# A change to a kernel

A Trainium2 kernel in Tile for eight cores. Each change is traced through the code before it is run; then its result is given, and at the end why.

## The inputs

From the reference program:

~~~python
kernel_name = 'mk_adj_resnorm_d4_adj_512_45ee3c'
~~~

The reference program's inputs, by name, type and shape, before any split over the cores:

~~~text
x: bfloat16 [2708, 512]
adj: bfloat16 [2708, 2708]
L0_gnn_W: bfloat16 [512, 512]
L0_gnn_b: bfloat16 [512]
L1_gnn_W: bfloat16 [512, 512]
L1_gnn_b: bfloat16 [512]
L2_gnn_W_stack: bfloat16 [2, 512, 1024]
L3_gnn_W: bfloat16 [8, 512, 64]
L3_gnn_b: bfloat16 [8, 64]
~~~

## The kernel

This version passes the check below.

~~~python
from concourse import bass, mybir
from concourse.replica_groups import get_cc_xor_peer_info
BF = mybir.dt.bfloat16
F32 = mybir.dt.float32
OP = mybir.AluOpType
ACT = mybir.ActivationFunctionType
AX = mybir.AxisListType
ET = mybir.EngineType
NN = 2708
D = 512
R8 = 8
Q = 113
QP = 114
QM = 112
NS = 7
NT = 3
NO = Q * NT
NP = NO * R8
GROUPS = [list(range(8))]
NK = NS * NT
NM = QM * NT * R8
NL = NN - NM
ROWS = "R p f -> S p R f"
def input_shard_spec():
    return {}
def kernel(tc, ins, outs):
    nc = tc.nc
    x_d, a_d = ins["x"], ins["adj"]
    out = outs[0]
    pid = nc.sync.partition_id()
    start = nc.s_assert_within(pid * 336, 0, 2352, skip_runtime_bounds_check_because="a core index is at most 7")
    last2 = nc.s_assert_within(
        (pid & 3) + NM + 16, 0, NN - 1, skip_runtime_bounds_check_because="a core index is at most 7")
    with (
        tc.sbuf_pool(name="sb", bufs=1) as sb,
        tc.psum_pool(name="ps", bufs=8) as ps,
        tc.manual_schedule(engines={ET.PE, ET.Pool, ET.DVE, ET.Activation, ET.SP}),
    ):
        uid = [0]
        def nm_(p):
            uid[0] += 1
            return "%s_%d" % (p, uid[0])
        def bank(shape, dt=F32):
            return ps.tile(shape, dt, tag="b", name=nm_("bk"))
        def S(shape, dt=BF, tag=None, name="t"):
            n = nm_(name)
            return sb.tile(shape, dt, tag=tag or n, name=n)
        def blk(b, n):
            return b[:, 0:n * QP].rearrange("p (a b) -> p a b", a=n)[:, :, 0:Q]
        tails = [S([128, D]) for _ in range(4)]
        nc.vector.memset(tails[0][:], 0.0)
        anat = [S([Q, NN], tag=tg) for tg in ("p0", "p1", "bigC0")]
        xtail = S([128, D])
        nc.gpsimd.memset(xtail[:], 0.0)
        xs = [S([128, NS, D], tag="bigA%d" % t) for t in range(NT)]
        xp = x_d[0:NM, :].rearrange("(p s) f -> p (s f)", s=NK)
        def tail_row(m, t):
            return m[bass.ds(last2, 1), :] if t == 2 else m[bass.ds(pid + (NM + 8 * t), 1), :]
        def load_a(rt):
            nc.sync.dma_start(
                out=anat[rt][0:QM, :],
                in_=a_d[bass.ds(start, 336), :].rearrange("(q t) c -> t q c", t=NT)[rt])
            nc.sync.dma_start(out=anat[rt][QM:Q, :], in_=tail_row(a_d, rt))
        def load_x(eng, j, s0=0, s1=NS):
            eng.dma_start(
                out=xs[j][:, s0:s1, :].rearrange("p s f -> p (s f)"),
                in_=xp[:, (NS * j + s0) * D:(NS * j + s1) * D])
        load_x(nc.scalar, 0, 0, 2)
        load_a(0)
        load_a(1)
        load_x(nc.sync, 0, 2, NS)
        load_a(2)
        load_x(nc.sync, 1, 0, 4)
        load_x(nc.sync, 1, 4, NS)
        wsl = S([64, 2, D])
        whsl, w1sl = S([128, D]), S([64, D])
        wst = ins["L2_gnn_W_stack"][:, :, :]
        nc.sync.dma_start(out=whsl[:], in_=wst.rearrange("l f e -> (l f) e")[bass.ds(pid * 128, 128), 0:D])
        nc.sync.dma_start(out=w1sl[:], in_=ins["L1_gnn_W"][bass.ds(pid * 64, 64), :])
        nc.sync.dma_start(
            out=wsl[:], in_=wst[:, bass.ds(pid * 64, 64), D:2 * D].rearrange("l f e -> f l e"))
        load_x(nc.sync, 2)
        for g in range(NT):
            nc.sync.dma_start(out=xtail[32 * g:32 * g + NL, :], in_=x_d[NM:NN, :])
        xown = S([Q, NT, D])
        nc.sync.dma_start(
            out=xown[0:QM, :, :], in_=x_d[bass.ds(start, 336), :].rearrange("(q t) f -> q t f", t=NT))
        for t in range(NT):
            nc.sync.dma_start(out=xown[QM:Q, t, :], in_=tail_row(x_d, t))
        w0 = S([128, 4, D])
        nc.sync.dma_start(out=w0[:], in_=ins["L0_gnn_W"][:, :].rearrange("(c p) o -> p c o", p=128))
        b0, b1, b3 = S([Q, D]), S([Q, D]), S([Q, D])
        nc.sync.dma_start(out=b0[:], in_=ins["L0_gnn_b"][:].partition_broadcast(Q))
        nc.sync.dma_start(out=b1[:], in_=ins["L1_gnn_b"][:].partition_broadcast(Q))
        wh = [S([128, 4, D]) for l in range(2)]
        w3 = S([128, 4, 8, 64])
        def late_loads():
            nc.gpsimd.memset(b3[0:1, 0:1], 0.0)
            nc.sync.dma_start(
                out=b3[:], in_=ins["L3_gnn_b"][:, :].rearrange("h e -> (h e)").partition_broadcast(Q))
            for l in range(2):
                nc.sync.dma_start(out=wh[l][:], in_=wst[l, :, 0:D].rearrange("(c p) o -> p c o", p=128))
            for h in range(8):
                nc.sync.dma_start(
                    out=w3[:, :, h, :], in_=ins["L3_gnn_W"][h, :, :].rearrange("(c p) e -> p c e", p=128))
        nc.scalar.preload_act_table_set("natural_log_exp_and_others")
        ident = S([128, 128])
        nc.gpsimd.memset(ident[:], 1.0)
        nc.gpsimd.affine_select(
            out=ident[:], in_=ident[:], compare_op=OP.is_equal, fill=0.0, base=0,
            pattern=[[-1, 128]], channel_multiplier=1,
        )
        eps = S([128, 2], F32)
        nc.gpsimd.memset(eps[:, 0:1], 1e-5)
        nc.gpsimd.memset(eps[:, 1:2], 1e-8)
        atail = S([128, NT, Q])
        nc.gpsimd.memset(atail[:], 0.0)
        atail3 = S([128, Q])
        nc.gpsimd.memset(atail3[:], 0.0)
        ptl = S([128, NT, Q])
        nc.gpsimd.memset(ptl[:], 0.0)
        ptl2 = S([64, Q])
        nc.gpsimd.memset(ptl2[:], 0.0)
        pt2 = [ptl2[0:32, :], ptl2[32:64, :]]
        for tl in tails[1:]:
            nc.gpsimd.memset(tl[:], 0.0)
        def warm(n):
            b = bank([128, 512])
            for i in range(n):
                nc.tensor.matmul(
                    b[:], lhsT=tails[0][:, 0:128], rhs=tails[0][:], start=(i == 0), stop=(i == n - 1),
                    skip_group_check=True)
        warm(10)
        at = [S([128, NS, NT, Q]) for t in range(NT)]
        deg, degm, dinv, rsum, dis, dg = (S([Q, NT], F32) for _ in range(6))
        diag = S([Q, NT, Q])
        at3 = [atail3[32 * rt:32 * rt + 32, :] for rt in range(NT)]
        junks = S([Q, 4, NP], tag="gt")
        def transpose_a(rt):
            av = anat[rt][:, 0:NM].rearrange("q (p s) -> q s p", s=NK)
            for t in range(NT):
                b = bank([128, 1024], BF)
                for s in range(NS):
                    nc.tensor.transpose(
                        b[:, s * QP:s * QP + Q], av[:, NT * s + t, :], ident[:Q, :Q])
                if t == 2:
                    nc.tensor.transpose(
                        b[:NL, NS * QP:NS * QP + Q], anat[rt][:, NM:NN], ident[:Q, :Q])
                    nc.vector.tensor_copy(atail[:NL, rt, :], b[:NL, NS * QP:NS * QP + Q])
                    nc.vector.tensor_copy(atail3[32 * rt:32 * rt + NL, :], b[:NL, NS * QP:NS * QP + Q])
                if t == 1:
                    nc.scalar.copy(at[t][:, :, rt, :], blk(b, NS))
                else:
                    nc.vector.tensor_copy(at[t][:, :, rt, :], blk(b, NS))
        def degrees(rt):
            c = slice(rt, rt + 1)
            nc.vector.tensor_scalar(
                out=junks[:, rt, 0:NN], in0=anat[rt][:], scalar1=0.0, scalar2=None,
                op0=OP.not_equal, op1=OP.add, accum_out=deg[:, c])
            nc.vector.tensor_scalar(out=degm[:, c], in0=deg[:, c], scalar1=1.0, scalar2=None, op0=OP.max)
            nc.vector.tensor_scalar(out=dg[:, c], in0=degm[:, c], scalar1=1.0, scalar2=None, op0=OP.add)
            nc.vector.tensor_scalar(
                out=diag[:, rt, :], in0=ident[:Q, :Q], scalar1=dg[:, c], scalar2=None, op0=OP.mult)
            nc.vector.reciprocal(dinv[:, c], degm[:, c])
            nc.scalar.activation(
                out=junks[:, 3, 0:NN], in_=anat[rt][:], func=ACT.Copy, accum_out=rsum[:, c])
        def agg(acc, rt, xk, xtl, ak, atl, ts, s0=0, s1=NS, first=False, last=False, fs=range(4)):
            for t in (ts if isinstance(ts, tuple) else (ts,)):
                for s in range(s0, s1) if t < NT else (0,):
                    for f in fs:
                        fsl = slice(f * 128, (f + 1) * 128)
                        lhsT = xk[t][:, s, fsl] if t < NT else xtl[:, fsl]
                        rhs = ak[t][:, s, rt, :] if t < NT else atl[:, rt, :]
                        two = isinstance(acc, list)
                        o = acc[f // 2][:, (f % 2) * Q:(f % 2) * Q + Q] if two else acc[:, f * Q:(f + 1) * Q]
                        nc.tensor.matmul(
                            o, lhsT=lhsT, rhs=rhs,
                            start=(first and s == 0 and (f % 2 == 0 if two else f == 0)),
                            stop=(last and (f % 2 == 1 if two else f == 3)), skip_group_check=True)
        def agg_tails(accs, xtl, atl, rts=range(NT), fresh=()):
            for f in range(4):
                for k, rt in enumerate(rts):
                    r = slice(32 * k, 32 * k + 32)
                    acc = accs[rt]
                    two = isinstance(acc, list)
                    o = acc[f // 2][:, (f % 2) * Q:(f % 2) * Q + Q] if two else acc[:, f * Q:(f + 1) * Q]
                    nc.tensor.matmul(
                        o, lhsT=xtl[r, f * 128:(f + 1) * 128], rhs=atl[k],
                        start=(rt in fresh and (f % 2 == 0 if two else f == 0)), stop=False,
                        skip_group_check=True, tile_position=(32 * k, 0))
        def evac(acc, rt):
            g = S([128, 4, Q], tag="aggT%d" % rt)
            nc.scalar.copy(g[:].rearrange("p a b -> p (a b)"), acc[:, 0:4 * Q])
            return g
        def agg_end(acc, rt, between, *args, dve=False, tail=True):
            g = S([128, 4, Q], tag="aggT%d" % rt)
            for h in range(2):
                agg(acc[h:h + 1] * 2, rt, *args, (NT - 1, NT) if tail else NT - 1, last=True, fs=(2 * h, 2 * h + 1))
                (nc.vector.tensor_copy if dve and h else nc.scalar.copy)(
                    g[:, 2 * h:2 * h + 2, :].rearrange("p a b -> p (a b)"), acc[h][:, 0:2 * Q])
                if h == dve:
                    between()
            return g
        def proj(g, w, p=None):
            fresh = p is None
            p = bank([Q, 512]) if fresh else p
            for f in range(4):
                rhs = w[:, f]
                o = p[:] if len(rhs.shape) == 2 else p[:].rearrange("q (r o) -> q r o", r=R8)
                nc.tensor.matmul(
                    o, lhsT=g[:, f, :], rhs=rhs, start=(fresh and f == 0), stop=(f == 3), skip_group_check=True)
            return p
        st = S([Q, NT, 6], F32)
        mv = S([Q, NT, 2], F32)
        rs = S([Q, NT], F32)
        def ln_stats(y, rt):
            nc.vector.bn_stats(out=st[:, rt, :], in_=y)
            nc.vector.bn_aggr(out=mv[:, rt, :], in_=st[:, rt, :])
        def rstd(rt):
            nc.scalar.activation(out=rs[:, rt:rt + 1], in_=mv[:, rt, 1:2], func=ACT.Ln, bias=eps[:Q, 0:1])
            nc.scalar.activation(out=rs[:, rt:rt + 1], in_=rs[:, rt:rt + 1], func=ACT.Exp, scale=-0.5)
        def norm(o, y, rt, sc=None, eng=None):
            (eng or nc.vector).tensor_scalar(
                out=o, in0=y, scalar1=mv[:, rt, 0:1],
                scalar2=(rs[:, rt:rt + 1] if sc is None else sc),
                op0=OP.subtract, op1=OP.mult)
        def ytile(rt):
            return S([Q, D], F32, tag="y%d" % rt)
        def res(which):
            return [S([Q, D], F32, tag="%s%d" % (which, rt)) for rt in range(NT)]
        def big(which):
            return [S([128, NS, D], tag="big%s%d" % (which, t)) for t in range(NT)]
        def bigT():
            return S([128, NT, R8, 4, Q], tag="gt")
        def xrow(rt):
            return S([Q, D], tag="xr%d" % rt)
        def make_xT(xr, rt):
            b = bank([128, 1024], BF)
            for f in range(4):
                nc.tensor.transpose(b[:, f * QP:f * QP + Q], xr[:, f * 128:(f + 1) * 128], ident[:Q, :Q])
            o = S([128, 4, Q], tag="xTo%d" % rt)
            nc.scalar.copy(o[:], blk(b, 4))
            return o
        def send_rows(cc, g, tl, xr, rt, sem, ng):
            n = cc.remote_dma_broadcast_einops(
                g[rt][:], xr[0:QM, :], remote_sem=sem, repeat="R (a s) f -> S (R a) s f", sizes=dict(a=16))
            for k in range(ng):
                n += cc.remote_dma_broadcast_einops(
                    tl[32 * k + rt * 8:32 * k + (rt + 1) * 8, :], xr[QM:Q, :], remote_sem=sem,
                    repeat="R p f -> S (R p) f")
            return n
        def share_row(cc, g, tl, xr, rt, sem, ng=1):
            n = send_rows(cc, g, tl, xr, rt, sem, ng)
            cc.wait_inc(sem, n, acquire=[g[rt][:]] + [
                tl[32 * k + rt * 8:32 * k + (rt + 1) * 8, :] for k in range(ng)])
        def send_T(cc, gT, xT, rt, sem):
            return cc.remote_dma_broadcast_einops(
                gT[:, rt, :, :, :].rearrange("p r f q -> p r (f q)"), xT[:].rearrange("p f q -> p (f q)"),
                remote_sem=sem, repeat=ROWS)
        a0 = (xs, xtail, at, atail)
        accs = {}
        def agg0(rt, j, s0=0, s1=NS, first=False):
            for s in range(s0, s1):
                k = NS * j + s
                for f in range(4):
                    nc.tensor.matmul(
                        accs[rt][:, f * Q:(f + 1) * Q], lhsT=xs[j][:, s, f * 128:(f + 1) * 128],
                        rhs=at[k % NT][:, k // NT, rt, :], start=(first and s == 0 and f == 0), stop=False,
                        skip_group_check=True)
        def fin0(rt):
            for f in range(4):
                nc.tensor.matmul(
                    accs[rt][:, f * Q:(f + 1) * Q], lhsT=xown[:, rt, f * 128:(f + 1) * 128],
                    rhs=diag[:, rt, :], start=False, stop=(f == 3), skip_group_check=True)
            return evac(accs[rt], rt)
        g1 = big("B")
        x1 = res("ra")
        sc1 = S([Q, NT], F32)
        mfull = S([128, 2, 4, R8, 64])
        whT = S([128, R8, D], tag="bigC1")
        w1g = S([128, R8, 256], tag="pT0")
        w1T = w1g[:].rearrange("p r (c o) -> p c r o", c=4)
        cm = tc.collective(replica_groups=GROUPS, shared_outs=[g[:] for g in g1] + [tails[0][:], mfull[:], whT[:], w1g[:]], sems=5)
        cc = cm.__enter__()
        inc = []
        ys = []
        ys = {}
        def post0(rt, p):
            y = ys[rt] = ytile(rt)
            nc.vector.scalar_tensor_tensor(
                out=y[:], in0=p[:], scalar=dinv[:, rt:rt + 1], in1=b0[:], op0=OP.mult, op1=OP.add)
            nc.vector.scalar_tensor_tensor(
                out=y[:], in0=y[:], scalar=0.0, in1=xown[:, rt, :], op0=OP.max, op1=OP.add)
            ln_stats(y[:], rt)
        def post0b(rt):
            rstd(rt)
            nc.vector.tensor_tensor(out=sc1[:, rt:rt + 1], in0=rs[:, rt:rt + 1], in1=dis[:, rt:rt + 1], op=OP.mult)
            xr = xrow(rt)
            norm(xr[:], ys[rt][:], rt, sc1[:, rt:rt + 1])
            share_row(cc, g1, tails[0], xr, rt, cc.sems[rt], NT)
        transpose_a(0)
        accs[0] = bank([128, 512])
        agg0(0, 0, 0, 1, first=True)
        transpose_a(1)
        agg0(0, 0, 1, NS)
        degrees(0)
        accs[1] = bank([128, 512])
        agg0(1, 0, 0, 4, first=True)
        transpose_a(2)
        degrees(1)
        degrees(2)
        nc.scalar.activation(out=dis[:], in_=rsum[:], func=ACT.Ln, bias=eps[:Q, 1:2])
        nc.scalar.activation(out=dis[:], in_=dis[:], func=ACT.Exp, scale=-0.5)
        agg0(1, 0, 4, NS)
        accs[2] = bank([128, 512])
        agg0(2, 0, first=True)
        pay, wsT = S([128, 768]), S([128, 2, 4, 64])
        b = bank([128, 1024], BF)
        for c in range(4):
            nc.tensor.transpose(b[:, 128 * c:128 * c + 128], whsl[:, 128 * c:128 * c + 128], ident[:])
        for c in range(4):
            nc.tensor.transpose(
                b[:, 512 + 64 * c:576 + 64 * c], w1sl[:, 128 * c:128 * c + 128], ident[:64, :64])
        nc.scalar.copy(pay[:], b[:, 0:768])
        b = bank([128, 1024], BF)
        for l in range(2):
            for e in range(4):
                nc.tensor.transpose(
                    b[:, (4 * l + e) * 64:(4 * l + e) * 64 + 64], wsl[:, l, e * 128:(e + 1) * 128], ident[:64, :64])
        nc.scalar.copy(wsT[:].rearrange("p l e o -> p (l e o)"), b[:, 0:512])
        incw = cc.remote_dma_broadcast_einops(whT[:], pay[:, 0:512], remote_sem=cc.sems[4], repeat=ROWS)
        incw += cc.remote_dma_broadcast_einops(w1g[:], pay[:, 512:768], remote_sem=cc.sems[4], repeat=ROWS)
        cc.wait_inc(cc.sems[4], incw, acquire=[whT[:], w1g[:]])
        agg0(0, 1)
        agg0(1, 1)
        agg0(0, 2)
        agg_tails(accs, xtail, at3)
        e0 = fin0(0)
        agg0(1, 2, 0, 4)
        post0(0, proj(e0, w0))
        agg0(1, 2, 4, NS)
        e1 = fin0(1)
        post0b(0)
        agg0(2, 1, 0, 4)
        post0(1, proj(e1, w0))
        agg0(2, 1, 4, NS)
        msl = S([128, 2, 4, 64])
        agg0(2, 2)
        e2 = fin0(2)
        post0b(1)
        for l in range(2):
            b = bank([128, 512])
            for f in range(4):
                for e in range(4):
                    nc.tensor.matmul(
                        b[:, f * 64:(f + 1) * 64], lhsT=whT[:, 4 * l + f, e * 128:(e + 1) * 128], rhs=wsT[:, l, e, :],
                        start=(f == 0 and e == 0), stop=(f == 3 and e == 3), skip_group_check=True)
            nc.scalar.copy(msl[:, l, :, :].rearrange("p a b -> p (a b)"), b[:, 0:256])
        post0(2, proj(e2, w0))
        post0b(2)
        incm = cc.remote_dma_broadcast_einops(
            mfull[:].rearrange("p l f r o -> p (l f) r o"), msl[:].rearrange("p l f o -> p (l f) o"),
            remote_sem=cc.sems[3], repeat="R p b o -> S p b R o")
        cc.wait_inc(cc.sems[3], incm, acquire=[mfull[:]])
        late_loads()
        cm.__exit__(None, None, None)
        for rt in range(NT):
            norm(x1[rt][:], ys[rt][:], rt, eng=nc.gpsimd)
            nc.gpsimd.tensor_tensor(out=x1[rt][:], in0=x1[rt][:], in1=b1[:], op=OP.add)
        def conv(args, w, post, postb, mid=lambda i: None, end=None):
            acc = [bank([128, 512]) for _ in range(2)]
            acc.append([bank([128, 512]) for _ in range(2)])
            for rt in range(NT):
                agg(acc[rt], rt, *args, 0, first=True)
            agg(acc[0], 0, *args, 1)
            agg(acc[1], 1, *args, 1)
            agg_tails(acc, args[1], at3)
            agg(acc[0], 0, *args, 2, last=True)
            e = evac(acc[0], 0)
            agg(acc[1], 1, *args, 2, 0, 4)
            post(0, proj(e, w))
            agg(acc[1], 1, *args, 2, 4, NS, last=True)
            e = evac(acc[1], 1)
            postb(0)
            agg(acc[2], 2, *args, 1, 0, 4)
            post(1, proj(e, w))
            agg(acc[2], 2, *args, 1, 4, NS)
            mid(0)
            e = agg_end(acc[2], 2, lambda: postb(1), *args, tail=False)
            if end is not None:
                end(e)
                return
            mid(1)
            post(2, proj(e, w))
            mid(2)
            postb(2)
        def qproj(l, xT, rt):
            q = S([128, 4, Q], tag="qT%d" % rt)
            b = bank([128, 512])
            for o in range(4):
                for f in range(4):
                    nc.tensor.matmul(
                        b[:, o * Q:(o + 1) * Q],
                        lhsT=mfull[:, l, f, 2 * o:2 * o + 2, :].rearrange("p r o -> p (r o)"), rhs=xT[:, f, :],
                        start=(f == 0 and o == 0), stop=(f == 3 and o == 3), skip_group_check=True)
            nc.scalar.copy(q[:].rearrange("p a b -> p (a b)"), b[:, 0:4 * Q])
            return q
        g2, g2T = big("C"), bigT()
        x2 = res("rb")
        xTo, qT, xrs, ys, inc, incT = {}, {}, {}, {}, [], []
        cm = tc.collective(
            replica_groups=GROUPS, shared_outs=[g[:] for g in g2] + [g2T[:]] + [tails[1][:]], sems=2 * NT)
        cc = cm.__enter__()
        def post1(rt, p):
            y = ys[rt] = ytile(rt)
            nc.vector.scalar_tensor_tensor(
                out=y[:], in0=p[:], scalar=dis[:, rt:rt + 1], in1=x1[rt][:], op0=OP.mult, op1=OP.add)
            ln_stats(y[:], rt)
        def post1b(rt):
            rstd(rt)
            xrs[rt] = xrow(rt)
            norm(xrs[rt][:], ys[rt][:], rt)
        def share_T(rt):
            xTo[rt] = make_xT(xrs[rt], rt)
            n = send_T(cc, gT_next, xTo[rt], rt, cc.sems[rt])
            cc.wait_inc(cc.sems[rt], n, acquire=[gT_next[:, rt, :, :, :]])
        gT_next = g2T
        def mid1(i):
            if i > 0:
                qT[i - 1] = qproj(0, xTo[i - 1], i - 1)
            if i < 2:
                share_T(i)
            if i == 1:
                share_row(cc, g2, tails[1], xrs[0], 0, cc.sems[NT], 2)
        conv((g1, tails[0], at, atail), w1T, post1, post1b, mid1)
        def late1(k):
            if k == 1:
                share_T(2)
                return
            qT[2] = qproj(0, xTo[2], 2)
            for rt in range(1, NT):
                share_row(cc, g2, tails[1], xrs[rt], rt, cc.sems[NT + rt], 2)
            cm.__exit__(None, None, None)
            for rt in range(NT):
                norm(x2[rt][:], ys[rt][:], rt, eng=nc.gpsimd)
        def gat(g, tl, gT, qT, w, p2tag, post, postb, late, mid=lambda i: None):
            pT = [S([128, NS, NT, Q], tag="pT%d" % t) for t in range(NT)]
            rinv = S([Q, NT], F32)
            nb = [S([Q, 10], F32, tag="nb%d" % rt) for rt in range(NT)]
            s6 = [S([Q, NT, 2], F32, tag="s6_%d" % rt) for rt in range(NT)]
            sw = [S([Q, NT, 2], F32, tag="sw_%d" % rt) for rt in range(NT)]
            cf = [S([Q, NT], F32, tag="cf%d" % rt) for rt in range(NT)]
            ps_ = [S([Q, NP], tag=tg) for tg in ("p0", "p1", p2tag)]
            parts = {}
            def scores(rt, t):
                bs = parts[rt, t] = []
                for h in range(2):
                    b = bank([Q, 512])
                    n = 4 - h
                    last = t == NT - 1 and h == 1
                    for f in range(4):
                        rhs = gT[:, t, :, f, 0:QM].rearrange("p r (a s) -> p s r a", a=16)[:, 4 * h:4 * h + n]
                        nc.tensor.matmul(
                            b[:, 0:128 * n].rearrange("p (s r a) -> p s r a", s=n, a=16), lhsT=qT[rt][:, f, :],
                            rhs=rhs, start=(f == 0), stop=(f == 3 and not last), skip_group_check=True)
                    if last:
                        for f in range(4):
                            nc.tensor.matmul(
                                b[:, 384:408].rearrange("p (t r) -> p t r", t=NT), lhsT=qT[rt][:, f, :],
                                rhs=gT[:, :, :, f, QM], start=False, stop=(f == 3), skip_group_check=True)
                        nc.vector.memset(b[:, 404:408], -1e30)
                    w_ = (408 if last else 384) if h else 512
                    k = 3 * t + 1 + h
                    nc.vector.tensor_reduce(
                        out=nb[rt][:, k:k + 1], in_=b[:, 0:w_], axis=AX.X, op=OP.max, negate=True)
                    bs.append((b, w_))
                lo = 3 * t if t else 1
                nm = nb[rt][:, 3 * t + 3:3 * t + 4]
                nc.vector.tensor_reduce(out=nm, in_=nb[rt][:, lo:3 * t + 3], axis=AX.X, op=OP.min)
            def exps(rt, t):
                bs = parts.pop((rt, t))
                nm = nb[rt][:, 3 * t + 3:3 * t + 4]
                if t == NT - 1:
                    nc.scalar.activation(
                        out=cf[rt][:], in_=nb[rt][:, 3:10:3], func=ACT.Exp, scale=-1.0, bias=nm)
                    for u in range(NT - 1):
                        pv = ps_[rt][:, 896 * u:896 * u + 896]
                        nc.vector.tensor_scalar(
                            out=pv, in0=pv, scalar1=cf[rt][:, u:u + 1], scalar2=None, op0=OP.mult)
                for h in range(2):
                    b, w_ = bs[h]
                    c0 = 896 * t + 512 * h
                    nc.scalar.activation(
                        out=ps_[rt][:, c0:c0 + w_], in_=b[:, 0:w_], func=ACT.Exp,
                        bias=nm, accum_out=s6[rt][:, t, h:h + 1])
            def sums(rt):
                nc.vector.tensor_tensor(
                    out=sw[rt][:], in0=s6[rt][:], in1=cf[rt][:].unsqueeze(2).to_broadcast([Q, NT, 2]), op=OP.mult)
                nc.vector.tensor_reduce(out=rinv[:, rt:rt + 1], in_=sw[rt][:], axis=AX.XY, op=OP.add)
                nc.vector.reciprocal(rinv[:, rt:rt + 1], rinv[:, rt:rt + 1])
            def ptrans(rt):
                p = ps_[rt]
                for t in range(NT):
                    b = bank([128, 1024], BF)
                    for s in range(NS):
                        nc.tensor.transpose(
                            b[:, s * QP:s * QP + Q], p[:, 896 * t + 128 * s:896 * t + 128 * s + 128], ident[:Q, :Q])
                    if t == NT - 1:
                        nc.tensor.transpose(b[:24, NS * QP:NS * QP + Q], p[:, 2688:2712], ident[:Q, :Q])
                    nc.vector.tensor_tensor(
                        out=pT[t][:, :, rt, :], in0=blk(b, NS), in1=at[t][:, :, rt, :], op=OP.mult)
                    if t == NT - 1:
                        nc.vector.tensor_tensor(
                            out=ptl[:24, rt, :] if rt == 0 else ptl2[32 * rt - 32:32 * rt - 8, :], in0=b[:24, NS * QP:NS * QP + Q], in1=atail[:24, rt, :], op=OP.mult)
            args = (g, tl, pT, ptl)
            for k, (rt, t) in enumerate(((0, 0), (1, 0), (0, 1), (1, 1), (2, 0), (0, 2), (1, 2), (2, 1))):
                scores(rt, t)
                if k == 1 or k == 2:
                    late(k)
                exps(rt, t)
            ptrans(0)
            scores(2, 2)
            exps(2, 2)
            ptrans(1)
            acc = bank([128, 512])
            for t in range(NT):
                agg(acc, 0, *args, t, first=(t == 0))
            agg(acc, 0, *args, NT, last=True)
            e = evac(acc, 0)
            ptrans(2)
            for rt in range(NT):
                sums(rt)
            post(0, proj(e, w), rinv)
            acc = bank([128, 512])
            acc2 = [bank([128, 512]) for _ in range(2)]
            agg(acc, 1, *args, 0, first=True)
            postb(0)
            agg(acc, 1, *args, 1)
            mid(0)
            agg_tails({1: acc, 2: acc2}, tl, pt2, rts=(1, 2), fresh=(2,))
            agg(acc, 1, *args, 2, last=True)
            e = evac(acc, 1)
            acc = acc2
            agg(acc, 2, *args, 0)
            post(1, proj(e, w), rinv)
            agg(acc, 2, *args, 1)
            mid(1)
            e = agg_end(acc, 2, lambda: postb(1), *args, dve=True, tail=False)
            mid(2)
            post(2, proj(e, w), rinv)
            postb(2)
        g3 = big("A")
        qT2 = {}
        cm2 = [None]
        def post2(rt, p, rinv):
            y = ytile(rt)
            nc.vector.scalar_tensor_tensor(
                out=y[:], in0=p[:], scalar=rinv[:, rt:rt + 1], in1=x2[rt][:], op0=OP.mult, op1=OP.add)
            xrs[rt] = S([Q, D], tag="xz%d" % rt)
            nc.vector.scalar_tensor_tensor(
                out=xrs[rt][:], in0=y[:], scalar=0.01, in1=y[:], op0=OP.mult, op1=OP.max)
        def mid2(i):
            nonlocal cc, gT_next
            if i == 0:
                gT_next = bigT()
                cm2[0] = tc.collective(
                    replica_groups=GROUPS, shared_outs=[g[:] for g in g3] + [gT_next[:]] + [tails[2][:]], sems=2 * NT)
                cc = cm2[0].__enter__()
            if i > 0:
                qT2[i - 1] = qproj(1, xTo[i - 1], i - 1)
            if i < 2:
                share_T(i)
                share_row(cc, g3, tails[2], xrs[i], i, cc.sems[NT + i], 2)
        gat(g2, tails[1], g2T, qT, wh[0], "bigB0", post2, lambda rt: None, late1, mid2)
        qT2[1] = qproj(1, xTo[1], 1)
        def late2(k):
            if k == 1:
                share_T(2)
                return
            share_row(cc, g3, tails[2], xrs[2], 2, cc.sems[NT + 2], 2)
            qT2[2] = qproj(1, xTo[2], 2)
            cm2[0].__exit__(None, None, None)
        x3 = [S([Q, D], tag="ra%d" % rt) for rt in range(NT)]
        ys3 = {}
        state = {}
        z1 = dict(xrs)
        def post3(rt, p, rinv):
            y = ys3[rt] = ytile(rt)
            nc.vector.scalar_tensor_tensor(
                out=y[:], in0=p[:], scalar=rinv[:, rt:rt + 1], in1=z1[rt][:], op0=OP.mult, op1=OP.add)
            nc.vector.scalar_tensor_tensor(
                out=y[:], in0=y[:], scalar=0.01, in1=y[:], op0=OP.mult, op1=OP.max)
            nc.vector.tensor_tensor(out=y[:], in0=y[:], in1=x2[rt][:], op=OP.add)
            ln_stats(y[:], rt)
        def post3b(rt):
            if rt == 0:
                state["g4"] = big("B")
                state["cm"] = tc.collective(
                    replica_groups=GROUPS, shared_outs=[g[:] for g in state["g4"]] + [tails[3][:]], sems=NT)
                state["cc"] = state["cm"].__enter__()
            c, g4 = state["cc"], state["g4"]
            rstd(rt)
            xr = xrow(rt)
            norm(xr[:], ys3[rt][:], rt)
            share_row(c, g4, tails[3], xr, rt, c.sems[rt], NT)
        gat(g3, tails[2], gT_next, qT2, wh[1], "bigC0", post3, post3b, late2)
        state["cm"].__exit__(None, None, None)
        for rt in range(NT):
            norm(ys3[rt][:], ys3[rt][:], rt, eng=nc.gpsimd)
            nc.gpsimd.tensor_tensor(out=x3[rt][:], in0=ys3[rt][:], in1=b3[:], op=OP.add)
        g5 = [S([Q, R8, D], tag="bigC%d" % t) for t in range(NT)]
        cm5 = tc.collective(replica_groups=GROUPS, shared_outs=[g[:] for g in g5], sems=NT)
        cc = cm5.__enter__()
        w3f = w3[:].rearrange("p c h e -> p c (h e)")
        def post4(rt, p):
            y = ys[rt] = ytile(rt)
            nc.vector.tensor_tensor(out=y[:], in0=p[:], in1=x3[rt][:], op=OP.add)
            ln_stats(y[:], rt)
        def post4b(rt):
            rstd(rt)
            xrs[rt] = xrow(rt)
            norm(xrs[rt][:], ys[rt][:], rt)
        def end4(e):
            rt = NT - 1
            halves = [slice(0, 256), slice(256, 512)]
            p = [bank([Q, 512]) for _ in halves]
            st2, nmr = S([Q, 2, 6], F32), S([Q, 1], F32)
            for h, c in enumerate(halves):
                nc.tensor.matmul(
                    p[h][:, 0:256], lhsT=ident[:Q, :Q], rhs=x3[rt][:, c], start=True, stop=False,
                    skip_group_check=True)
            for h, c in enumerate(halves):
                for f in range(4):
                    nc.tensor.matmul(
                        p[h][:, 0:256], lhsT=e[:, f, :], rhs=w3f[:, f, c], start=False, stop=(f == 3),
                        skip_group_check=True)
                nc.vector.bn_stats(out=st2[:, h, :], in_=p[h][:, 0:256])
            nc.vector.bn_aggr(out=mv[:, rt, :], in_=st2[:])
            rstd(rt)
            nc.vector.scalar_tensor_tensor(
                out=nmr[:], in0=mv[:, rt, 0:1], scalar=-1.0, in1=rs[:, rt:rt + 1], op0=OP.mult, op1=OP.mult)
            xrs[rt] = xrow(rt)
            norm(xrs[rt][:, halves[0]], p[0][:, 0:256], rt)
            nc.scalar.activation(
                out=xrs[rt][:, halves[1]], in_=p[1][:, 0:256], func=ACT.Identity, bias=nmr[:],
                scale=rs[:, rt:rt + 1])
        conv((state["g4"], tails[3], at, atail), w3f, post4, post4b, end=end4)
        for arm in tc.SwitchCoreId([ET.Pool, ET.SP]):
            lg = arm.logical
            if lg % 8:
                to = get_cc_xor_peer_info(lg, lg % 8, node_id_4=arm.node_id_4)
                for t in range(NT):
                    cc.remote_dma(
                        g5[t][:, lg % 8, :], xrs[t][:], remote_sem=cc.sems[t], pid=to.peer_pid,
                        routing_id=to.peer_routing_id, dma_engine_mask=to.peer_dma_mask)
            else:
                n = sum(
                    bin(get_cc_xor_peer_info(lg + r, r, node_id_4=arm.node_id_4).peer_dma_mask).count("1")
                    for r in range(1, R8))
                cc.wait_entry_barrier(synchronizes=[g[:] for g in g5])
                for t in range(NT):
                    cc.wait_inc(cc.sems[t], n, acquire=[g5[t][:]])
                for t in range(NT):
                    om = out[0:NM, :].rearrange("(r q t) f -> t q r f", r=R8, t=NT)[t]
                    n = min(R8, NL - R8 * t)
                    ot = out[NM + R8 * t:NM + R8 * t + n, :].unsqueeze(0)
                    nc.sync.dma_start(out=om[:, 0, :], in_=xrs[t][0:QM, :])
                    nc.sync.dma_start(out=ot[:, 0, :], in_=xrs[t][QM:Q, :])
                    nc.sync.dma_start(out=om[:, 1:, :], in_=g5[t][0:QM, 1:, :])
                    nc.sync.dma_start(out=ot[:, 1:, :], in_=g5[t][QM:Q, 1:n, :])
        cm5.__exit__(None, None, None)
~~~

## The check

Each version is built for the chip and then run in the instruction-level simulator with its race detector on. The run must end, and the outputs must be finite and agree with the reference within bounds. A version can fail by a data race, a semaphore race, a deadlock, NaN or inf, wrong values, a read of memory that it has not written, or a refusal by the build. The simulator fills memory that was never written with NaN and refuses most reads of bytes that still belong to an earlier tile. Tile gives a tile its slot at its first write; tiles of one tag take their slots in the order in which the code first writes them, while other ready work may be reordered; a deadlock over slots is found when the kernel is built.

## Change 1, to the kernel above

~~~diff
--- before.py
+++ after.py
@@ -57,9 +57,10 @@
         def tail_row(m, t):
             return m[bass.ds(last2, 1), :] if t == 2 else m[bass.ds(pid + (NM + 8 * t), 1), :]
         def load_a(rt):
-            nc.sync.dma_start(
-                out=anat[rt][0:QM, :],
-                in_=a_d[bass.ds(start, 336), :].rearrange("(q t) c -> t q c", t=NT)[rt])
+            for q0, q1 in ((0, 64), (64, QM)) if rt == 0 else ((0, QM),):
+                nc.sync.dma_start(
+                    out=anat[rt][q0:q1, :],
+                    in_=a_d[bass.ds(start, 336), :].rearrange("(q t) c -> t q c", t=NT)[rt][q0:q1])
             nc.sync.dma_start(out=anat[rt][QM:Q, :], in_=tail_row(a_d, rt))
         def load_x(eng, j, s0=0, s1=NS):
             eng.dma_start(
@@ -130,7 +131,7 @@
                 nc.tensor.matmul(
                     b[:], lhsT=tails[0][:, 0:128], rhs=tails[0][:], start=(i == 0), stop=(i == n - 1),
                     skip_group_check=True)
-        warm(10)
+        warm(8)
         at = [S([128, NS, NT, Q]) for t in range(NT)]
         deg, degm, dinv, rsum, dis, dg = (S([Q, NT], F32) for _ in range(6))
         diag = S([Q, NT, Q])
@@ -138,14 +139,20 @@
         junks = S([Q, 4, NP], tag="gt")
         def transpose_a(rt):
             av = anat[rt][:, 0:NM].rearrange("q (p s) -> q s p", s=NK)
+            parts = ((0, 64), (64, Q)) if rt == 0 else ((0, Q),)
+            bs = [bank([128, 1024], BF) for _ in range(NT)]
+            for q0, q1 in parts:
+                for t in range(NT):
+                    b = bs[t]
+                    for s in range(NS):
+                        nc.tensor.transpose(
+                            b[:, s * QP + q0:s * QP + q1], av[q0:q1, NT * s + t, :], ident[q0:q1, q0:q1])
+                    if t == 2:
+                        nc.tensor.transpose(
+                            b[:NL, NS * QP + q0:NS * QP + q1], anat[rt][q0:q1, NM:NN], ident[q0:q1, q0:q1])
             for t in range(NT):
-                b = bank([128, 1024], BF)
-                for s in range(NS):
-                    nc.tensor.transpose(
-                        b[:, s * QP:s * QP + Q], av[:, NT * s + t, :], ident[:Q, :Q])
+                b = bs[t]
                 if t == 2:
-                    nc.tensor.transpose(
-                        b[:NL, NS * QP:NS * QP + Q], anat[rt][:, NM:NN], ident[:Q, :Q])
                     nc.vector.tensor_copy(atail[:NL, rt, :], b[:NL, NS * QP:NS * QP + Q])
                     nc.vector.tensor_copy(atail3[32 * rt:32 * rt + NL, :], b[:NL, NS * QP:NS * QP + Q])
                 if t == 1:
@@ -300,9 +307,9 @@
             share_row(cc, g1, tails[0], xr, rt, cc.sems[rt], NT)
         transpose_a(0)
         accs[0] = bank([128, 512])
-        agg0(0, 0, 0, 1, first=True)
+        agg0(0, 0, 0, 2, first=True)
         transpose_a(1)
-        agg0(0, 0, 1, NS)
+        agg0(0, 0, 2, NS)
         degrees(0)
         accs[1] = bank([128, 512])
         agg0(1, 0, 0, 4, first=True)
~~~

### Trace

1. Hunks, in order.
   - `load_a`: for rt 0 the 112-row load becomes two SP DMAs, rows 0:64 and 64:112 of tag "p0".
   - `warm(10)` becomes `warm(8)`: one PSUM tile of tag "b".
   - `transpose_a`: three tag "b" tiles are made at once. For rt 0 every transpose splits into rows 0:64 and 64:113, writing columns `s*QP+q0 : s*QP+q1`. The evacuation loop follows all transposes.
   - `agg0(0, 0, 0, 1)` and `agg0(0, 0, 1, NS)` become 0..2 and 2..NS.

2. Load. `a_d[...].rearrange("(q t) c -> t q c", t=NT)[rt]` has shape [112, 2708]. Slices [0:64] and [64:112] give 64 and 48 rows, matching `anat[rt][q0:q1, :]`. Row 112 still comes from the `QM:Q` load. The union is rows 0..112, each written once, so `degrees(0)`, which reads `anat[rt][:]`, finds all bytes written. For rt 1 and 2 the loop has one trip, (0, 112), as before. The Trainium skill's engine-count rule gives 16 engines for both 64 and 48 rows, and completion is still tracked for each DMA by Tile. Nothing is lost here.

3. Warm. `start=(i == 0), stop=(i == n - 1)` with n=8 is still one group. The tile is never read and its slot is released after trip 7. This closes.

4. Slots. Does holding three banks at a time exhaust `bufs=8`? First writes run in this order: warm, three for rt 0, accs[0], three for rt 1. That is eight. accs[1] is next and needs the warm slot or an rt 0 slot. Warm's slot is freed by PE work already past. The rt 0 tiles are freed by the copies in `transpose_a(0)`, which depend on rt 0 transposes. The three rt 2 tiles and accs[2] then reuse slots freed by copies of rt 0 and rt 1. No copy depends on a later bank, so no cycle forms.

5. Evacuation order on each engine. DVE takes t=0, then atail, atail3 and t=2. ScalarE takes t=1. For rt 0 all 44 transposes come before the copies, and `agg0(0, 0, 0, 2)` comes after them on PE. Trip k=0 reads `at[0][:, 0, 0, :]`; trip k=1 reads `at[1][:, 0, 0, :]`, which `nc.scalar.copy(at[t][:, :, rt, :], blk(b, NS))` writes earlier. Are `xs[0]` slices 0 and 1 loaded? `load_x(nc.scalar, 0, 0, 2)` covers both. The later call covers s=2..6, so each s is added once, and `first and s == 0 and f == 0` fires once. The accumulation is unchanged.

6. Transpose shapes. First part: in [64, 128], identity [64, 64], out [128, 64]. Second part: in `av[64:113, ...]` is [49, 128], `ident[64:113, 64:113]` is a 49×49 identity, out [128, 49] at columns s*114+64 to s*114+112. The tail puts 20 partitions at 798+64 to 798+112 = 910, below 1024. Both SBUF operands start at partition 64, a permitted row position.

7. Odd count. The Trainium skill's PSUM page says a 2-byte transpose writes pairs and an odd last slot zeroes its partner. Second part: the start s*114+64 is even, 49 elements end at slot s*114+112, and its partner is s*114+113, the pad. `blk` reads 0:Q only. First part: 64 elements, even count and even start, no spill into slot 64. For s=6 the pad is slot 797, and the tail begins at 798. No wanted element is zeroed.

8. Bits. A 2-byte transpose clears the bank's bits, not the data, and it never accumulates. The part 0 columns therefore survive the part 1 writes, and the values would be right.

9. Row tiles. Which part of the array does each half use? K=64 from partition 0 uses rows 0..63. K=49 from partition 64 uses rows 64..112. These are disjoint row tiles of one tiling mode, where the old K=113 transposes spanned the whole array. Both halves write `b = bs[t]`, the same bank, over all four quadrants for s=0..6 and quadrant 0 for the tail.
   Issue order: bs[0] part 0 (7), bs[1] part 0 (7), bs[2] part 0 (8), then bs[0] part 1 (7), bs[1] part 1 (7), bs[2] part 1 (8).

10. What orders part 0 against part 1 in one bank? The Trainium skill's PSUM page says two TensorE writes from different row tiles may not reach one bank together, that software must synchronise them, and that an overlap raises a collision. Tile gives two TensorE instructions queue order only, and its exception names exactly this case, two row tiles into one bank. No explicit dependency appears in `transpose_a`. The only waits that part 1 brings are on the DMAs of rows 64:113, which say nothing about completion of part 0. No full-array matmul stands between the halves; all 22 part 0 transposes are row tile 0 and all part 1 ones are row tile 64.

11. Distance as a defence. Between the last part 0 write of bs[0] and its first part 1 write lie 15 transposes. For bs[2] the gap is 14. At roughly 25 to 55 ns each, that exceeds a single matmul's latency, and the TensorE page says matmuls start and end in program order. So an actual overlap in time is unlikely; the absence of an ordering edge remains. A check by time would see nothing, while a check by ordering would see two unordered writers of one bank.

12. Does the passing code mix row tiles in a bank? `agg_tails` gives row position 32*k only to `accs[rt]` of that k, so each bank sees one small row tile; its other writers, such as `agg0`, are 128-row matmuls overlapping every row group. The `w1sl` transposes use rows 0:64 after 128-row ones in the same bank, and those overlap in rows. `wsl` uses rows 0:64 only. The change is thus the first place where disjoint row tiles share a bank.

13. Weighing. Loads, slots, pairing, coverage and accumulation all close. The one open fault is the pair of row tiles, rows 0:64 and 64:113, writing the same `bs[t]` bank with only queue order between them. It is met in `transpose_a(0)`, before anything else of note. The counterweight is the 14-transpose distance and the in-order finish of matmuls, which would let a check by time pass. The forecast is a PSUM bank conflict reported between TensorE writes, with a pass as the main alternative.

Verdict before the run: it fails with a data race (chance of passing: 42 in 100).

### Result

The version failed with a data race.

~~~text
concourse.bass_interp.WorkerRaceCondition: Worker process crashed during simulation: 1 (exit code 1), 2 (exit code 1), 3 (exit code 1), 4 (exit code 1), 5 (exit code 1), 6 (exit code 1), 7 (exit code 1), 8 (exit code 1)
Worker 1 raised bass_rust.PsumBankConflict: PSUM bank conflict (core 0): PE WRITE(bk_54_207) and the earlier PE WRITE(bk_54_207) both use PSUM bank 7, partitions 0-31, and nothing orders them: the earlier instruction is PE instruction #30 and engine PE is only synchronized with PE instructions through #0. PSUM collision: two Tensor Engine matmuls from different row tiles (stationary operands at SBUF partitions 0 and 64, tiling mode 64x128) write the same PSUM bank quadrant (partitions 0-127 and 0-127) without ordering. The PE array runs different row tiles of one tiling mode concurrently; on t [cut]
Prior Instruction I-216 :  PE Matmult out=[dt.bfloat16@bk_54_207_set+684:[[1024, 128], [1, 64]]] in=[dt.bfloat16@t_23_154_set:[[128, 64], [1, 64]], dt.bfloat16@t_5_109_set+18:[[2708, 64], [21, 128]]] start_tensor_calc=True stop_tensor_calc=True is_transpose=True tile_size=(64, 128) tile_position=(0, 0) ldweights=False  layer=timed_kernel
Current Instruction I-232 :  PE Matmult out=[dt.bfloat16@bk_54_207_set+64:[[1024, 128], [1, 49]]] in=[dt.bfloat16@t_23_154_set+8256:[[128, 49], [1, 49]], dt.bfloat16@t_5_109_set+173312:[[2708, 49], [21, 128]]] start_tensor_calc=True stop_tensor_calc=True is_transpose=True tile_size=(64, 128) tile_position=(64, 0) ldweights=False  layer=timed_kernel
Prior Instruction Traceback:
File "kernel.py", line 308, in kernel
transpose_a(0)
File "kernel.py", line 148, in transpose_a
nc.tensor.transpose(
~~~

## Trying a fix

Steps 9 and 10 found this fault: the conflict in bk_54_207, bank 7, pairs I-216 (offset 684 = 6*114, rows 0:64) with I-232 (offset 64, rows 64:113). Each row half needs its own PSUM tile, which keeps the split load and split transposes.

~~~diff
--- before.py
+++ after.py
@@ -141,8 +141,7 @@
             av = anat[rt][:, 0:NM].rearrange("q (p s) -> q s p", s=NK)
             parts = ((0, 64), (64, Q)) if rt == 0 else ((0, Q),)
-            bs = [bank([128, 1024], BF) for _ in range(NT)]
             for q0, q1 in parts:
                 for t in range(NT):
-                    b = bs[t]
+                    b = bank([128, 1024], BF)
                     for s in range(NS):
                         nc.tensor.transpose(
@@ -151,13 +150,12 @@
                         nc.tensor.transpose(
                             b[:NL, NS * QP + q0:NS * QP + q1], anat[rt][q0:q1, NM:NN], ident[q0:q1, q0:q1])
-            for t in range(NT):
-                b = bs[t]
-                if t == 2:
-                    nc.vector.tensor_copy(atail[:NL, rt, :], b[:NL, NS * QP:NS * QP + Q])
-                    nc.vector.tensor_copy(atail3[32 * rt:32 * rt + NL, :], b[:NL, NS * QP:NS * QP + Q])
-                if t == 1:
-                    nc.scalar.copy(at[t][:, :, rt, :], blk(b, NS))
-                else:
-                    nc.vector.tensor_copy(at[t][:, :, rt, :], blk(b, NS))
+                        nc.vector.tensor_copy(
+                            atail[:NL, rt, q0:q1], b[:NL, NS * QP + q0:NS * QP + q1])
+                        nc.vector.tensor_copy(
+                            atail3[32 * rt:32 * rt + NL, q0:q1], b[:NL, NS * QP + q0:NS * QP + q1])
+                    if t == 1:
+                        nc.scalar.copy(at[t][:, :, rt, q0:q1], blk(b, NS)[:, :, q0:q1])
+                    else:
+                        nc.vector.tensor_copy(at[t][:, :, rt, q0:q1], blk(b, NS)[:, :, q0:q1])
         def degrees(rt):
             c = slice(rt, rt + 1)
~~~

Every bank now sees one row tile until its copy has read it, and the copies cover columns 0:64 and 64:113 without reading the pad. Warm, six halves and accs[0] fill the eight slots; later tiles wait only for copies that depend on nothing later, so no cycle forms. The remaining risk is a second fault behind the first, such as the 20-partition tail transpose of rows 64:113, which the failed run never reached. Chance of passing: 86 in 100.

The patched version passed the check.

The pass confirms that one PSUM tile per row half closes the conflict and that the values agree; the patched version was not run on a chip. It cures the fault and keeps the split. It takes six banks for rt 0 instead of three, and ten copies instead of five. "later tiles wait only for copies" is false: `warm`'s bank has no copy, only matmuls. "Each row half needs its own PSUM tile" says too much: a wait for the first half's completion before the second half's writes would meet the rule too. `warm(8)` and the moved `agg0` bounds were not tested alone.

## Why change 1 failed

The deciding rule stands in the message and in the Trainium skill's PSUM page: different row tiles may not access one bank at the same time, and software must synchronise them. Queue order does not count as that synchronisation. Before the change, each transpose in `transpose_a` took all Q rows at once, so no bank there saw two disjoint row tiles.

On a chip the hazard class is real (collision error or wrong sums), yet matmuls start and finish in program order and 14 or more transposes lie between, so actual harm here is unclear; not run.

The trace in hindsight. Steps 9 and 10 decided it, and they hold. Recounted: 22 transposes per part, 44 in all; gaps of 15 for `bs[0]` and `bs[1]` and 14 for `bs[2]`. Step 11's claim that overlap is "unlikely" is a time estimate and stays not run. The result settles the doubt left there: the checker asks for an ordering, and distance along the queue is not one. The failing run stopped too early to confirm the values; the patched version, which keeps the split load and the same column positions, passed, in agreement with steps 2, 7 and the column arithmetic of step 6. Its slots differ from those of step 4, since rt 0 now takes six banks.

To carry over. When a transpose or matmul is split over its contraction rows into disjoint row tiles of one tiling mode, check that each row tile writes its own PSUM tile, or that a wait for the earlier row tile's completion or an explicit drain stands between the two; TensorE queue order, even with many instructions between, does not order two row tiles of one tiling mode in one bank quadrant.
